# A change to a kernel

A Trainium2 kernel in raw Bass. Each change is traced through the code before it is run; then its result is given, and at the end why.

## The inputs

From the reference program:

~~~python
kernel_name = 'mk_audio_tower_d2_tok_audfeat512_r4_ba1c73'
~~~

The reference program's inputs, by name, type and shape:

~~~text
x: float32 [32, 750, 64]
L0_tok_W: float32 [1024, 128]
L0_tok_b: float32 [128]
L0_tok_gamma: float32 [128]
L0_tok_beta: float32 [128]
L0_attn_A_log: float32 [128, 16]
L0_attn_ln_gamma: float32 [128]
L0_attn_ln_beta: float32 [128]
L0_attn_delta_W: float32 [128, 1]
L0_attn_delta_b: float32 [1]
L0_attn_B_W: float32 [128, 2048]
L0_attn_B_b: float32 [2048]
L0_attn_C_W: float32 [128, 2048]
L0_attn_C_b: float32 [2048]
L0_attn_D_W: float32 [128, 128]
L0_attn_D_b: float32 [128]
L0_attn_D_scale: float32 [128]
L0_attn_key_W: float32 [128, 64]
L0_attn_key_b: float32 [64]
L0_attn_recall_W: float32 [64, 128]
L0_attn_recall_b: float32 [128]
L0_attn_gate_W: float32 [128, 1]
L0_attn_gate_b: float32 [1]
L0_attn_M: float32 [64, 64]
L0_ffn_w_gating: float32 [128, 6]
L0_ffn_gamma: float32 [128]
L0_ffn_w1: float32 [6, 128, 512]
L0_ffn_w2: float32 [6, 512, 128]
L1_attn_qkv_w: float32 [384, 128]
L1_attn_qkv_b: float32 [384]
L1_attn_rpb: float32 [16, 13]
L1_attn_proj_w: float32 [128, 128]
L1_attn_proj_b: float32 [128]
L1_ffn_router_w: float32 [11, 128]
L1_ffn_W1: float32 [6, 128, 341]
L1_ffn_b1: float32 [6, 341]
L1_ffn_W2: float32 [6, 341, 128]
L1_ffn_b2: float32 [6, 128]
~~~

## The kernel

This version passes the check below. Parts that the changes do not touch are left out, as marked.

~~~python
import math
from contextlib import ExitStack
import concourse.bass as bass
from concourse import mybir
def audio_tower(nc, t, out):
    f32 = mybir.dt.float32
    f32r = mybir.dt.float32r
    ALU = mybir.AluOpType
    ACT = mybir.ActivationFunctionType
    AX = mybir.AxisListType.X
    B, L, D = out.shape
    CB = 4
    NCH = B // CB
    NP = NCH // 2
    CT = CB * L
    TOK = B * L
    G = L + 1
    NS = 16
    NE = 6
# ... lines 20 to 23 left out
    NR = -(-NE * (FF - FT * D) // D)
    NU = NE + 1
    NT1 = NE * FT + NR
    K = 7
# ... lines 28 to 30 left out
    LG0 = 400
    TS = 128
    NTILE = (TOK + NE * (TS - 1)) // TS
    NTILE += NTILE % 2
    NTHR = -(-TOK // TS)
# ... lines 36 to 41 stand in the diff
    NH = NCH // HB
    names = [("tok_b", 1), ("ln_gamma", 1), ("ln_beta", 1), ("D_b", 1), ("D_scale", 1),
             ("recall_b", 1), ("ffn_gamma", 1), ("qkv_b", 3), ("A_log", NS), ("B_b", NS),
# ... lines 45 to 50 left out
    with ctx:
        def sb(name, shape, dt=f32):
            return ctx.enter_context(nc.sbuf_tensor("s_" + name, shape, dt))
        def sem(name):
            return ctx.enter_context(nc.semaphore(name))
        xfm = sb("xfm", [128, TOK])
        xnfm = sb("xnfm", [128, TOK])
        H = sb("H", [L, B, D])
# ... lines 59 to 62 left out
        w_D = sb("w_D", [128, 128])
        w_mem = sb("w_mem", [128, 128])
# ... lines 65 to 70 stand in the diff
        rs2 = sb("rs2", [L, 2, 2, CB])
        rstd, rstd2 = rs2[:, :, 0], rs2[:, :, 1]
# ... lines 73 to 84 left out
        gate = sb("gate", [L, B])
        LS = -(-L // 16) * 16
        slot = sb("slot", [LS, B], mybir.dt.uint32)
        R_COLS = 10 * TOK + 1
        R = sb("R", [128, R_COLS])
        psum = ctx.enter_context(nc.psum_tensor("psum", [128, 8, 512], f32))
# ... lines 91 to 93 left out
        XROWS = EMPTY + (NTILE - TOK // TS) * TS
        x_sorted = nc.dram_tensor("x_sorted", (XROWS + (LS - L) * B, XD), f32, kind="Internal").ap()
        y_rows = nc.dram_tensor("y_rows", (TOK + XROWS, D), f32, kind="Internal").ap()
        taken = [0]
        def fresh():
            taken[0] = 0
        def take(*shape, parts=128):
            n = 1
            for s in shape:
                n *= s
            view = R[0:parts, taken[0]:taken[0] + n]
            taken[0] += n
            assert taken[0] <= R_COLS
            if len(shape) > 1:
                ax = "abcd"[:len(shape)]
                view = view.rearrange("p (" + " ".join(ax) + ") -> p " + " ".join(ax),
                                      **{x: s for x, s in zip(ax, shape)})
            return view
        def bank(b, parts=128, n=CT):
# ... lines 113 to 116 left out
        stage_done = sem("stage_done")
# ... lines 118 to 124 left out
        def wait_apart(eng, s, value):
            eng.wait_ge(s, value)
            if not isinstance(value, int):
                eng.sem_inc(apart, 1)
        class Tally:
            def __init__(self, eng, s):
                self.eng, self.sem, self.base, self.n = eng, s, 0, 0
            def add(self, ins):
                self.n += 1
                return ins.then_inc(self.sem, 1)
            def wait(self, apart=False):
                (wait_apart(self.eng, self.sem, self.base + self.n) if apart
                 else self.eng.wait_ge(self.sem, self.base + self.n))
            def loop(self, trips, per):
                start = self.base + self.n
                with self.eng.Fori(0, trips) as i:
                    self.base, self.n = start + i * per, 0
                    yield i
                    assert self.n == per, (self.n, per)
# ... lines 144 to 150 stand in the diff
            return tile[:, bass.ds(c * CB, CB), :]
        def col(name, k=0):
            return cols[:, at[name] + k:at[name] + k + 1]
        class Norm:
            def __init__(self, tag, n, second=False):
                self.n = n
                self.var_ready = sem(tag + "_var_ready")
                self.rstd_ready = sem(tag + "_rstd_ready")
# ... lines 159 to 161 left out
                self.xT_ready = sem(tag + "_xT_ready")
                self.xT_free = sem(tag + "_xT_free")
        def norm_stats(dve, nm, step, src, u, two=False):
            for j in range(CB):
                step.add(dve.bn_stats(stat[:, u, j, :], src[:, j, :]))
            step.wait(True)
            for j in range(CB):
                ins = dve.bn_aggr(mv[:, u, j, :], stat[:, u, j, :])
            if two:
                step.add(ins)
                step.wait(True)
                var = mv[:, u, :, 1]
                step.add(dve.tensor_scalar(pa2[:, u, 0, :], var, EPS, None, ALU.add))
                step.add(dve.tensor_scalar(pa2[:, u, 1, :], var, 1.0 + EPS, EPS * EPS, ALU.mult, ALU.add))
                step.wait()
                step.add(dve.reciprocal(inv2[:, :], pa2[:, u, 0, :]))
                step.wait()
                ins = dve.tensor_tensor(pa2[:, u, 1, :], pa2[:, u, 1, :], inv2[:, :], ALU.mult)
            ins.then_inc(nm.var_ready, 1)
        def norm_pool(pool, nm, step, u, c, ready, two):
            if two:
                wait_apart(pool, nm.xs1_ready, c + 1)
                last = pool.tensor_tensor(rs2[:, u], pa2[:, u], mhalf2[:, :, :], ALU.pow)
            else:
                step.add(pool.tensor_scalar(pa[:, u, :], mv[:, u, :, 1], 1.0, EPS, ALU.mult, ALU.add))
                step.wait()
                last = pool.tensor_tensor(rstd[:, u, :], pa[:, u, :], mhalf, ALU.pow)
            last.then_inc(ready, 1)
        def norm_apply(dve, nm, u, c, two=False):
            dve.wait_ge(nm.xT_ready, nm.n * (c + 1))
            if two:
                dve.wait_ge(nm.xs1_ready, c + 1)
            for j in range(CB):
                ins = dve.tensor_scalar(xs[:, u, j, :], H[:, bass.ds(c * CB + j, 1), :].rearrange("p a d -> p (a d)"),
                                        mv[:, u, j, 0:1], rstd[:, u, j:j + 1], ALU.subtract, ALU.mult)
            ins.then_inc(nm.xs_ready, 1)
        def norm_second(act, nm, u, c, keep=None):
            wait_apart(act, nm.xs_ready, c + 1)
            if keep is None:
                wait_apart(act, nm.xT_ready, nm.n * (c + 1))
# ... lines 202 to 207 left out
        def norm_transposes(pe, nm, u, c, banks):
            for w in range(nm.n):
                if w:
                    pe.wait_ge(nm.xs1_ready, c + 3)
                else:
                    pe.wait_ge(nm.xs_ready, c + 1)
                pe.wait_ge(nm.xT_free, nm.n * c + w + 1)
                b = banks[w if nm.n == 2 else u]
                for j in range(CB):
                    ins = pe.transpose(psum[:, b, j * L:(j + 1) * L], (xs1 if w else xs)[:, u, j, :], ident[0:L, 0:L])
                ins.then_inc(nm.xT_ready, 1)
        def norm_copies(act, nm, u, c, banks, scale=None, bias=None, dst=xfm, hi=None):
            for w in range(nm.n):
                wait_apart(act, nm.xT_ready, 2 * nm.n + nm.n * c + w + 1)
                b = banks[w if nm.n == 2 else u]
                if w == 0:
                    if nm.n == 1 and hi is not None:
                        ins = act.activation(fm(hi, u), bank(b), ACT.Copy)
                    else:
                        ins = act.activation(dst[:, u] if dst is lgx else fm(dst, c), bank(b), ACT.Copy)
                else:
                    act.activation(fm(hi, c), bank(b), ACT.Identity, scale=scale, bias=bias)
                    ins = act.activation(fm(xnfm, c), bank(b), ACT.Identity, scale=scale, bias=bias)
                ins.then_inc(nm.xT_free, 1)
# ... lines 232 to 300 left out
        r1 = take(B, parts=L)
        r2 = take(B, parts=L)
        r3 = take(B, parts=L)
# ... lines 304 to 311 left out
        before = take(L, parts=L)
        ones = take(L, parts=L)
        sign = take(NE, parts=L)
        first_n = take(NE, parts=L)
        token = take(B, XD - D, parts=L)
        thr = take(NE, NTHR, parts=1)
        tile_no = take(NTILE, parts=1)
        tile_at = take(NTILE, NE, parts=1)
        tile_rest = take(NTILE, parts=1)
# ... lines 321 to 335 stand in the diff
        tile_ready, slot_ready, id_ready = sem("tile_ready"), sem("slot_ready"), sem("id_ready")
        NSL = 4
        assert NTILE % NSL == 0
        w1 = take(NSL, HID)
        w2 = take(NE, HT, D)
# ... lines 341 to 347 stand in the diff
        seen_mm = sem("seen_mm")
        xt_ready = [sem("xt_ready0"), sem("xt_ready1")]
        xT_mm = sem("xT_mm")
        xeT_ready = sem("xeT_ready")
        h_mm = sem("h_mm")
        hid_ready = sem("hid_ready")
        o_mm = sem("o_mm")
# ... lines 355 to 365 stand in the diff
        W_AT = R_COLS - B * D - W_COLS
        taken[0] = W_AT
# ... lines 368 to 377 left out
        b2T = take(NE)
        pwT = take(NE, NPART, parts=CB)
# ... lines 380 to 387 stand in the diff
        P_hi, P_lo = (x[0:OH, 2 * CT:4 * CT].rearrange("p (u t) -> p u t", u=2) for x in (xn_hi, xn_lo))
        spread_r = xn_hi[0:OH, 4 * CT:4 * CT + K * D].rearrange("p (o d) -> p o d", o=K)
        spread_ready, P_hi_ready = sem("spread_ready"), sem("P_hi_ready")
        pv = take(2, CT)
# ... lines 392 to 398 stand in the diff
        prod_r, S_mm, S_ready = sem("at_prod"), sem("S_mm"), sem("S_ready")
        ST_ready, sub_done, exp_done, P_ready = sem("ST_ready"), sem("sub_done"), sem("exp_done"), sem("P_ready")
# ... lines 401 to 407 left out
        facc = take(CT)
        ftmp = take(3, CT)
        def product_slot(c, o):
            if o == 0:
# ... lines 412 to 418 stand in the diff
        zs = take(8, parts=CB)
        euler = take(1, parts=CB)
# ... lines 421 to 423 left out
        ewp = take(NE, NPART, parts=CB)
        ewr = take(NE, parts=CB)
# ... lines 426 to 431 stand in the diff
        srep_ready, lgt_mm, rt_max, rt_exp = sem("srep_ready"), sem("lgt_mm"), sem("rt_max"), sem("rt_exp")
        wc_ready = sem("wc_ready")
        ew_mm, ew_ready, og_scaled = sem("ew_mm"), sem("ew_ready"), sem("og_scaled")
# ... lines 435 to 451 left out
        def unit_out(eng, f, e):
            if e == NE:
                eng.wait_ge(fr_out, f + 1)
            else:
                eng.wait_ge(fo_free, f * NE + e + 1)
# ... lines 457 to 461 left out
        def _(sp):
# ... lines 463 to 495 left out
                              (tile_at, "tile_at"), (tile_rest, "tile_rest")):
# ... lines 497 to 499 left out
            for dst, name in ((w_qkv, "w_qkv"), (w_proj, "w_proj"), (sel, "sel"), (spread, "spread"),
                              (rpb_w, "rpb_w"), (posc, "posc")):
                sp.dma_start(dst, t[name]).then_inc(wE_ready, 16)
# ... lines 503 to 505 left out
            sp.wait_ge(tile_ready, 2)
            x_at = [sp.alloc_register("x_at0"), sp.alloc_register("x_at1")]
            w_at = [sp.alloc_register("w_at%d" % s) for s in range(NSL)]
            def load_rows(t_, u):
                sp.reg_load(x_at[u], tile_x[0:1, bass.ds(t_, 1)])
                rows_from(t_, u)
            def rows_from(t_, u):
# ... lines 513 to 554 stand in the diff
            with sp.Fori(0, NP - 1) as i:
                for u in range(2):
# ... lines 557 to 564 left out
            sp.wait_ge(out_done[0], 16 * (NP + 1))
            sp.wait_ge(out_done[1], 16 * (NP + CB))
        @block.gpsimd
        def _(pool):
# ... lines 569 to 583 left out
            def rstd_stream(c):
                pool.wait_ge(nA.var_ready, c + 1)
                norm_pool(pool, nA, step, c % 2, c, nA.rstd_ready, True)
            def split_x(c):
                pool.wait_ge(nA.xT_free, 2 + 2 * c + 2)
# ... lines 589 to 612 left out
            def rstd_c(c):
                pool.wait_ge(nC.var_ready, c + 1)
                norm_pool(pool, nC, step, c % 2, c, nC.rstd_ready, True)
            def scatter(i, lo, hi):
                for b in range(i * BP + lo, i * BP + hi):
                    pool.indirect_dma_start(x_sorted, bass.IndirectOffsetOnAxis(ap=slot[:, b:b + 1], axis=0),
                                            XN[:, b, :], None)\
                        .then_inc(scat_first if i < NP - 1 else scat_last, 16)
# ... lines 621 to 628 left out
            for i in range(NP):
                pool.wait_ge(nC.xs1_ready, 2 + 2 * i + 2)
                pool.wait_ge(slot_ready, i + 1)
                if i < NP - 1:
# ... lines 633 to 635 left out
                    if i < NP - 2:
                        rstd_c(2 * i + 4)
# ... lines 638 to 651 stand in the diff
                g = f * NU + e
                if e == 1:
# ... lines 654 to 661 left out
            def rstd_e(c):
                u = 1 - c % 2
                pool.wait_ge(nE.var_ready, c + 1)
                step.add(pool.tensor_scalar(pa[:, u, :], mv[:, u, :, 1], 1.0, EPS, ALU.mult, ALU.add))
                step.add(pool.tensor_scalar(nmean[:, u, :], mv[:, u, :, 0], -1.0, 0.0, ALU.mult, ALU.add))
                step.wait()
                step.add(pool.tensor_tensor(rstd[:, u, :], pa[:, u, :], mhalf, ALU.pow))
                step.wait()
                pool.tensor_tensor(nmr[:, u, :], nmean[:, u, :], rstd[:, u, :], ALU.mult).then_inc(nE.rstd_ready, 1)
            def rstd_f(c):
                u = c % 2
                pool.wait_ge(nF.var_ready, c + 1)
# ... lines 674 to 678 left out
                pool.tensor_tensor(nmr[:, u, :], nmean[:, u, :], rstd[:, u, :], ALU.mult).then_inc(nF.rstd_ready, 1)
            def projection_bias(c):
                pool.wait_ge(nE.xs_ready, c + 1)
                h = seqs(H, c)
                pool.tensor_tensor(h, h, rows[0:L, 2:3, :].to_broadcast([L, CB, D]), ALU.add).then_inc(bias_added, 1)
# ... lines 684 to 686 left out
            def weighted_sum(c, after_second):
                for o in range(1, K):
# ... lines 689 to 691 left out
                    pool.tensor_tensor(pv[:, c % 2], pv[:, c % 2], product_slot(c, o), ALU.add).then_inc(pv_add, 1)
                    if o == 2:
# ... lines 694 to 700 stand in the diff
                    projection_bias(c - 1)
                if c + 1 < NCH:
                    rstd_e(c + 1)
# ... lines 704 to 718 left out
        def _(act):
# ... lines 720 to 724 left out
            act.sem_inc(y_fm_ready, 2)
            act.sem_inc(nA.xT_free, 2)
            def load_table(func, k):
                act.activation(unused[:, k:k + 1], ident[:, 0:1], func)
# ... lines 729 to 734 left out
            def embed_norm(c):
                u = c % 2
                act.wait_ge(nA0[1], c + 1)
                if c >= 2:
                    act.wait_ge(nA.var_ready, c - 1)
# ... lines 740 to 752 left out
            def first_minus(lo, hi):
                a, b = lo * CT, hi * CT
                act.wait_ge(delta_act, 2 * hi)
                return act.activation(ea[:, a:b], dl[:, 1 + a:1 + b], ACT.Exp, scale=A_neg[:, 0:1])
            def first_plus(lo, hi):
                a, b = lo * CT, hi * CT
                act.wait_ge(delta_act, 2 * hi)
                return act.activation(ra[:, 0, a:b], dl[:, a:b], ACT.Exp, scale=A_pos[:, 0:1])
            act.sem_inc(nA.xs1_ready, 2)
# ... lines 762 to 830 left out
            first_plus(NP, NCH).then_inc(ra_ready, 1)
# ... lines 832 to 850 left out
            act.sem_inc(nC.xT_free, 2)
# ... lines 852 to 861 left out
            act.sem_inc(nC.xs1_ready, 2)
# ... lines 863 to 871 left out
                    stream_row(c)
# ... lines 873 to 878 stand in the diff
                act.wait_ge(o_mm, t + 1)
                act.wait_ge(h_mm, t + 3)
                act.activation(hid[:, u].rearrange("p j t -> p (j t)"), psum[:, 2 + u, 0:HID], ACT.Gelu)\
                    .then_inc(hid_ready, 1)
            def rows_out(t, s, stored=None):
                if stored is not None:
                    act.wait_ge(ot_stored[s], stored)
                act.wait_ge(o_mm, t + 3)
                act.activation(ot[:, s], psum[:, 6 + s % 2, 0:D], ACT.Copy).then_inc(ot_ready, 1)
            gelu(0, 0)
            gelu(1, 1)
            for s in range(NSL):
                rows_out(s, s)
                gelu(s + 2, s % 2)
            with act.Fori(1, NTILE // NSL - 1) as i:
                for s in range(NSL):
# ... lines 895 to 911 stand in the diff
                act.wait_ge(nE.xT_ready, c + 1)
                for j in range(CB):
                    ins = act.activation(xs[:, u, j, :], H[:, c * CB + j, :], ACT.Identity,
                                         scale=rstd[:, u, j:j + 1], bias=nmr[:, u, j:j + 1])
                ins.then_inc(nE.xs_ready, 1)
            def rows_scaled(c):
                if c >= NCH:
                    return
                act.wait_ge(og_ready[c % 2], 16 * (c // 2) + 16)
# ... lines 921 to 928 stand in the diff
                if not 0 <= f < NCH:
                    return
                for layer, e, j in FFN[lo:hi]:
# ... lines 932 to 955 left out
            def qkv_out(c):
                for k, b in enumerate(qkv_banks(c)):
                    act.wait_ge(qkv_mm, c * 3 + k + 1)
                    act.activation(qkv[:, c % 2, k], bank(b), ACT.Identity,
                                   bias=qb if k == 0 else col("qkv_b", k),
                                   scale=SCALE if k == 0 else 1.0).then_inc(qkv_ready, 1)
            def scores_out(c):
                act.wait_ge(S_mm, 4 * (c + 1))
                act.activation(S_fm, bank(3, OH), ACT.Identity, bias=col("rpb_mid")[0:OH], scale=1.0).then_inc(S_ready, 1)
# ... lines 965 to 971 left out
            def normed_f(c):
                u = c % 2
                act.wait_ge(nF.rstd_ready, c + 1)
                act.wait_ge(nF.xT_ready, c + 1)
                for j in range(CB):
                    ins = act.activation(xs[:, u, j, :], H[:, c * CB + j, :], ACT.Identity,
                                         scale=rstd[:, u, j:j + 1], bias=nmr[:, u, j:j + 1])
                ins.then_inc(nF.xs_ready, 1)
# ... lines 980 to 996 stand in the diff
                gelus(c - 2, 14, 16)
# ... lines 998 to 1003 left out
                if c <= NCH:
                    normed_f(c - 1)
# ... lines 1006 to 1012 stand in the diff
                    rest_out(c - 2)
# ... lines 1014 to 1022 left out
        def _(dve):
# ... lines 1024 to 1061 left out
            def stream_moments(c):
# ... lines 1063 to 1073 left out
                dve.tensor_tensor(pa2[:, u, 1, :], pa2[:, u, 1, :], inv2[:, :], ALU.mult).then_inc(nA.var_ready, 1)
            def stream_norm(c):
                dve.wait_ge(nA.rstd_ready, c + 1)
# ... lines 1077 to 1086 left out
            def memory_weight():
                dve.wait_ge(prep_mm, 1)
                dve.tensor_copy(MR[:, :], psum[0:64, 7, 0:D]).then_inc(prep_cp, 1)
            def memory_bias():
                dve.wait_ge(prep_mm, 2)
                step.add(dve.tensor_copy(w_mem[:, :], psum[:, 7, 0:D]))
                dve.tensor_tensor(mem_b[:, :], psum[:, 7, D:D + 1], col("recall_b"), ALU.add).then_inc(prep_read, 1)
# ... lines 1094 to 1199 left out
            dve.sem_inc(hm_free, 2)
            dve.sem_inc(cT_free, 2)
            dve.sem_inc(id_ready, 2)
            dve.sem_inc(lg_free, 2)
            def memory_read(c):
# ... lines 1205 to 1211 left out
                dve.sem_inc(hm_free, 1)
                dve.tensor_tensor(cF[:, u], cF[:, u], fm(Y, c), ALU.add).then_inc(cF_ready, 1)
            def stream_sum(c):
# ... lines 1215 to 1219 left out
                dve.sem_inc(cT_free, 1)
# ... lines 1221 to 1225 left out
            def normed(c):
                dve.wait_ge(nC.rstd_ready, c + 1)
# ... lines 1228 to 1232 left out
            def tt(o, a, b, op):
                step.add(dve.tensor_tensor(o, a, b, op))
                step.wait()
            order = prio[0:L, 0:NE].rearrange("p (o e) -> p o e", o=1)
            def choose(i):
# ... lines 1238 to 1244 left out
                dve.sem_inc(lg_free, 2)
# ... lines 1246 to 1254 left out
                step.add(dve.tensor_tensor(ohS, oh8, by_expert(sign), ALU.mult))
            def place(i):
# ... lines 1257 to 1262 stand in the diff
                tt(rank, rank, ohS, ALU.mult)
# ... lines 1264 to 1316 stand in the diff
                step.add(dve.tensor_reduce(r1, ex, AX, ALU.max))
                tt(cand.rearrange("p (i k) e -> p i k e", i=NP), ex.rearrange("p (i k) e -> p i k e", i=NP),
                   ohE.rearrange("p i e k -> p i k e"), ALU.mult)
                tt(cand, ex, cand, ALU.subtract)
            def gate_ratio():
# ... lines 1322 to 1325 left out
                tt(r3, r3, r4, ALU.mult)
                tt(r3, r3, r1, ALU.add)
            def gate_scale():
                step.add(dve.tensor_scalar(r3, r3, 1e-9, None, ALU.add))
# ... lines 1330 to 1338 stand in the diff
            memory_read(0)
            memory_read(1)
            onto_stream(0)
            onto_stream(1)
            for i in range(NP):
# ... lines 1344 to 1353 left out
                if i == NP - 1:
                    dve.tensor_tensor(lg, lg, by_seq(r1, B), ALU.subtract).then_inc(rt_a, 1)
# ... lines 1356 to 1360 left out
            def tile_in(t, u):
                dve.wait_ge(xT_mm, t + 3)
                dve.tensor_copy(ids[:, bass.ds(t, 1)], xt[:, u, D:D + 1]).then_inc(id_ready, 1)
                dve.wait_ge(h_mm, t + 1)
                dve.tensor_scalar(xeT[:, u], psum[:, u, 0:TS], col("ffn_gamma"), None, ALU.mult).then_inc(xeT_ready, 1)
            tile_in(0, 0)
            tile_in(1, 1)
            gate_shares()
            tile_in(2, 0)
# ... lines 1370 to 1392 stand in the diff
            def per_head(x):
                return x.rearrange("p j (h o) -> p j h o", o=1).to_broadcast([L, CB, HEADS, K])
            def both_ends(x3, first, apart, step_l):
# ... lines 1396 to 1431 left out
            def weigh_rest(f, half):
# ... lines 1433 to 1436 left out
                r3 = fr[:, r].rearrange("p r (j l) -> p (r j) l", j=CB)
                w = wr[:, r].rearrange("p r (j o) -> p (r j) o", o=1).to_broadcast([D, RH * CB, L])
                dve.tensor_tensor(r3, r3, w, ALU.mult).then_inc(fr_weighed, 1)
            def store_chunk(g):
# ... lines 1441 to 1444 left out
                dve.tensor_tensor(fo[:, g % 2], bank_tm(7), seqs(H, g), ALU.add).then_inc(out_ready, 1)
# ... lines 1446 to 1471 left out
            def scores_less_max(c):
# ... lines 1473 to 1478 left out
                dve.tensor_tensor(p4, s4, per_head(mx[:, u]), ALU.subtract).then_inc(sub_done, 1)
# ... lines 1480 to 1488 left out
            def split_stream(c):
                dve.wait_ge(nF.xT_free, c + 3)
# ... lines 1491 to 1505 left out
            def router_rest(f):
                step.add(dve.scalar_tensor_tensor(zz[3], zz[2], -3e38, zz[0], ALU.mult, ALU.add))
                step.wait()
                dve.tensor_reduce(s1[3], zz[3], AX, ALU.max).then_inc(rt_max, 1)
# ... lines 1510 to 1526 left out
            def expert_weights(f):
# ... lines 1528 to 1534 left out
                dve.tensor_reduce(wr, wrt, AX, ALU.add).then_inc(ew_ready, 1)
                dve.wait_ge(ew_ready, f + 1)
            def offset(c, o):
                dve.wait_ge(pb_mm, c * K + o + 1)
                if c and o >= 3:
                    dve.wait_ge(pv_add, c * (K - 1) + o - 2)
# ... lines 1541 to 1557 stand in the diff
                tail = 0 <= f < NCH
                if 0 <= f - 1:
# ... lines 1560 to 1606 left out
        def _(pe):
            pe.sem_inc(y_mm, 2)
            pe.sem_inc(yT_ready, 2)
            pe.sem_inc(nA.xT_ready, 4)
            pe.sem_inc(yT_free, 2)
# ... lines 1612 to 1633 left out
            def delta(c):
                pe.wait_ge(nA.xT_free, 2 + 2 * c + 2)
# ... lines 1636 to 1789 left out
            def tile_in(t, u):
                pe.wait_ge(xt_ready[u], 8 * (t - u) + 16)
                pe.transpose(psum[:, u, 0:TS], xt[:, u, 0:D], ident[:, :]).then_inc(xT_mm, 1)
            e_new = [pe.alloc_register("e_new0"), pe.alloc_register("e_new1")]
# ... lines 1794 to 1798 left out
            def expert(reg):
                return pe.snap(reg, min_val=0, max_val=NE - 1)
# ... lines 1801 to 1809 left out
            def layer2(t, u, e):
                pe.wait_ge(hid_ready, t + 3)
                pe.wait_ge(ot_ready, t + 1)
                for j in range(HT):
                    ins = pe.matmul(psum[:, 6 + u, 0:D], hid[:, u, j], w2[:, bass.ds(e, 1), j].rearrange("p a d -> p (a d)"),
                                    start=(j == 0), stop=(j == HT - 1))
                ins.then_inc(o_mm, 1)
            pe.wait_ge(tile_ready, 2)
            for s in (xT_mm, h_mm, o_mm):
                pe.sem_inc(s, 2)
            def moe_step(t, s, more=True):
                u = s % 2
                layer1(t, s)
                if more:
                    next_expert(t + 1, 1 - u)
                    tile_in(t + 1, 1 - u)
                layer2(t - 1, 1 - u, expert(e_old[1 - u] if more else e_new[1 - u]))
            pe.wait_ge(cnt_read, NP + 1)
# ... lines 1828 to 1837 left out
            moe_step(2, 2)
            moe_step(3, 3)
            pe.wait_ge(tile_ready, 4)
# ... lines 1841 to 1861 stand in the diff
                    return
                for layer, e, j in FFN[lo:hi]:
# ... lines 1864 to 1908 left out
            def qkv_of(c):
                pe.wait_ge(nE.xT_free, c + 3)
# ... lines 1911 to 1952 left out
            def spread_out(c, o):
                if o == 0:
# ... lines 1955 to 1957 left out
                    if c:
                        pe.wait_ge(nF.var_ready, c)
# ... lines 1960 to 1966 left out
            def router_logits(f):
                pe.wait_ge(srep_ready, f + 1)
                pe.matmul(psum[0:CB, 5, 448:448 + NPART], srep, smallw[:, NE:NE + NPART], start=True, stop=True)\
                    .then_inc(lgt_mm, 1)
            def router_spread(f):
# ... lines 1972 to 1981 stand in the diff
            for o in range(K):
                spread_out(0, o)
                keep_busy(1, 2 * L)
# ... lines 1985 to 2043 left out
def kernel(**inp):
# ... lines 2045 to 2048 left out
    B, S, C = a["x"].shape
    L = (S - 16) // 8 + 1
    G, D, CB, NS, NE, K, HEADS = L + 1, 128, 4, 16, 6, 7, 16
# ... lines 2052 to 2079 left out
    TOK = B * L
    NTILE = (TOK + NE * 127) // 128
    NTILE += NTILE % 2
    NTHR = -(-TOK // 128)
    RX = TOK + 128
    spare = NTILE - TOK // 128
    XROWS = NE // 2 * RX + spare * 128
# ... lines 2087 to 2101 left out
    t["tile_no"] = np.arange(NTILE).astype(f)[None]
    t["tile_at"] = (np.where(s > 0, low, low + RX - 128)[None] - empty[:, None]
                    + 128 * s[None] * np.arange(NTILE)[:, None]).astype(f)[None]
# ... lines 2105 to 2128 left out
    first = np.clip(pos - K // 2, 0, L - K) - pos + K - 1
# ... lines 2130 to 2134 left out
    NR = -(-NE * FREST // D)
    lie = np.arange(NE * FREST)
    r1, r2, rb = np.zeros((D, NR * D), f), np.zeros((NR * D, D), f), np.zeros(NR * D, f)
# ... lines 2138 to 2147 left out
    parts = [(6,), (5, 1), (4, 2), (4, 1, 1), (3, 3), (3, 2, 1), (3, 1, 1, 1), (2, 2, 2), (2, 2, 1, 1),
             (2, 1, 1, 1, 1), (1, 1, 1, 1, 1, 1)]
# ... lines 2150 to 2163 left out
~~~

## The check

Each version is built for the chip and then run in the instruction-level simulator with its race detector on. The run must end, and the outputs must be finite and agree with the reference within bounds. A version can fail by a data race, a semaphore race, a deadlock, NaN or inf, wrong values, a read of memory that it has not written, or a refusal by the build. The simulator fills memory that was never written with NaN and refuses most reads of bytes that still belong to an earlier tile.

## Change 1, to the kernel above

~~~diff
--- before.py
+++ after.py
@@ -36,6 +36,8 @@
     N_SEEN = (B - 2 * CB) * L
     N_LOOSE = (NE * (TS - 1) - N_SEEN % TS) // TS * TS + N_SEEN % TS
     NFULL = (N_SEEN - N_LOOSE) // TS // 4 * 4
+    N_HEAD = NFULL + NE
+    assert NFULL >= (2 * CT + NE * (TS - 1)) // TS
     SCALE = float(D // HEADS) ** -0.5
     EPS = 1e-5
     HB = 2
@@ -65,6 +67,7 @@
         MR = sb("MR", [64, 128])
         keyb = sb("keyb", [64, 1])
         unused = sb("unused", [128, 2])
+        qb = unused[:, 1:2]
         mem_b = sb("mem_b", [128, 1])
         stat = sb("stat", [L, 2, CB, 6])
         mv = sb("mv", [L, 2, CB, 2])
@@ -144,7 +147,7 @@
                 self.base, self.n = start + trips * per, 0
         def stage_end(eng, k):
             eng.drain().then_inc(stage_done, 1)
-            eng.wait_ge(stage_done, 4 * (k - 3))
+            eng.wait_ge(stage_done, 4 * (k - 4))
         def fm(tile, c):
             return tile[:, bass.ds(c * CT, CT)]
         def seqs(tile, c):
@@ -321,15 +324,18 @@
         over = take(NE, NTHR, parts=1)
         n_tiles = take(NE, parts=1)
         n_listed = take(NE, parts=1)
-        start = take(2, 1 + NE, parts=1)
-        listed = take(1 + NE, parts=1)
-        shift = take(NE, parts=1)
-        t_cmp = take(NTILE, NE + 1, parts=1)
-        t_oh = take(NTILE, NE, parts=1)
+        start = take(2, 1 + 2 * NE, parts=1)
+        listed = take(1 + 2 * NE, parts=1)
+        shift = take(2, NE, parts=1)
+        head_n = take(NE, parts=1)
+        part_n = take(2, NE, parts=1)
+        first_k = take(2, NE, parts=1)
+        t_cmp = take(NTILE, 2 * NE + 1, parts=1)
+        t_oh = take(NTILE, 2 * NE, parts=1)
+        t_from = take(NTILE, 2 * NE, parts=1)
         t_exp = take(NTILE, parts=1)
         t_off = take(NTILE, parts=1)
         tile_x = take(NTILE, parts=1).bitcast(mybir.dt.int32)
-        ids = take(NTILE).bitcast(mybir.dt.uint32)
         tile_e = sb("tile_e", [1, NTILE], mybir.dt.int32)
         rt_const, token_ready, ones_ready = sem("rt_const"), sem("token_ready"), sem("ones_ready")
         cnt_mm, cum_ready, cnt_read = sem("cnt_mm"), sem("cum_ready"), sem("cnt_read")
@@ -341,7 +347,9 @@
         XN = take(B, XD, parts=LS)
         xt = take(2, XD)
         xeT = take(2, TS)
+        ot_at = taken[0]
         ot = take(NSL, D)
+        ids = take(NTILE).bitcast(mybir.dt.uint32)
         w1_ready = [sem("w1_ready%d" % s) for s in range(NSL)]
         w2_ready = sem("w2_ready")
         scat_first, scat_last = sem("scat_first"), sem("scat_last")
@@ -355,11 +363,11 @@
         ot_ready = sem("ot_ready")
         ot_stored = [sem("ot_stored%d" % s) for s in range(NSL)]
         og_ready = [sem("og_ready0"), sem("og_ready1")]
-        og_rest = sem("og_rest")
         d_end = taken[0]
         fresh()
         hid = take(2, HT, TS)
         assert taken[0] <= 6 * CT
+        hid_end = taken[0]
         taken[0] = R_COLS - B * D
         OG = take(B, D, parts=L)
         W_COLS = 3 * D + D + K * 2 * HEADS + K * D + OH + CT + 2 * NT1 * D + NR + NR * NE + NE + NE * NPART + NE * CB + D
@@ -380,8 +388,10 @@
         diag = take(NE, CB, parts=CB)
         ones4 = take(D, parts=CB)
         assert d_end <= W_AT and taken[0] == W_AT + W_COLS
-        fresh()
+        taken[0] = d_end
         qkv = take(2, 3, CT)
+        assert taken[0] <= W_AT
+        taken[0] = hid_end
         prod = take(K, CT)
         S_fm = take(CT, parts=OH)
         P_tm = take(2, CB, OH, parts=L)
@@ -392,7 +402,6 @@
         pv_t = take(2, CT)
         mx = take(2, CB, HEADS, parts=L)
         sm = take(2, CB, HEADS, parts=L)
-        qb = take(1)
         nE = Norm("e", 1)
         wE_ready, qb_ready = sem("wE_ready"), sem("qb_ready")
         qkv_mm, qkv_ready = sem("qkv_mm"), sem("qkv_ready")
@@ -412,7 +421,7 @@
                 return pv[:, c % 2]
             return xnfm[:, o * CT:(o + 1) * CT] if c == 0 else pv_t[:, o % 2]
         def qkv_banks(c):
-            return (0, 1, 4) if c == 1 else (6, 7, 3)
+            return ((4, 0, 1), (0, 1, 4))[c] if c < 2 else (6, 7, 3)
         fo = take(2, CB, D, parts=L)
         srep = take(CB)
         z = take(8, 16, parts=CB)
@@ -426,6 +435,7 @@
         ewd = take(NE, CB, parts=CB)
         ew = take(NE, CB)
         assert taken[0] <= W_AT
+        assert taken[0] <= ot_at
         nF = Norm("f", 1)
         wF_ready = sem("wF_ready")
         v1_hi_ready, v1_split, xf_split = sem("v1_hi_ready"), sem("v1_split"), sem("xf_split")
@@ -513,42 +523,50 @@
                 sp.wait_ge(id_ready, t_ + 1)
                 sp.dma_start(xt[:, u], x_sorted[bass.ds(sp.snap(x_at[u], min_val=0, max_val=XROWS - TS), TS)])\
                     .then_inc(xt_ready[u], 16)
-            def load_w1(t_, s):
+            def load_w1(t_, s, first=False):
                 sp.reg_load(w_at[s], tile_e[0:1, bass.ds(t_, 1)])
-                if not isinstance(t_, int):
+                if not first:
                     sp.wait_ge(h_mm, t_ - 1)
                 sp.dma_start(w1[:, s], t["w1"][:, bass.ds(sp.snap(w_at[s], min_val=0, max_val=NE - 1), 1)]
                              .rearrange("p a h -> p (a h)")).then_inc(w1_ready[s], 16)
             for s in range(2):
-                load_w1(s, s)
+                load_w1(s, s, True)
             for u in range(2):
                 sp.reg_load(x_at[u], tile_x[0:1, u:u + 1])
             sp.wait_ge(scat_first, 16 * (B - BP))
             for u in range(2):
                 rows_from(u, u)
             for s in range(2, NSL):
-                load_w1(s, s)
+                load_w1(s, s, True)
             with sp.Fori(0, NFULL // NSL - 1) as i:
                 for s in range(NSL):
                     load_rows(i * NSL + 2 + s, s % 2)
                     load_w1(i * NSL + 4 + s, s)
             sp.wait_ge(tile_ready, 4)
             sp.wait_ge(scat_last, 16 * BP)
-            with sp.Fori(NFULL // NSL - 1, NTILE // NSL - 1) as i:
+            with sp.Fori(NFULL // NSL - 1, NTILE // NSL - 2) as i:
                 for s in range(NSL):
                     load_rows(i * NSL + 2 + s, s % 2)
                     load_w1(i * NSL + 4 + s, s)
+            def load_expert_rows(c):
+                sp.dma_start(seqs(OG, c), y_rows[c * CT:(c + 1) * CT].rearrange("(b l) d -> l b d", l=L))\
+                    .then_inc(og_ready[c % 2], 16)
+            assert NTILE - NSL - 2 + 1 >= N_HEAD
+            for s in range(NSL):
+                load_rows(NTILE - NSL - 2 + s, s % 2)
+                load_w1(NTILE - NSL + s, s)
+                if s == 1:
+                    for r in range(NSL):
+                        sp.wait_ge(ot_stored[r], 16 * len(range(r, N_HEAD, NSL)))
+                    load_expert_rows(0)
+                    load_expert_rows(1)
             for u in range(2):
                 load_rows(NTILE - 2 + u, u)
             for s in range(NSL):
                 sp.wait_ge(ot_stored[s], 16 * (NTILE // NSL))
-            for c in range(NCH):
-                if c >= 2:
-                    sp.wait_ge(og_ready[c % 2], 16 * (c // 2))
-                n = 2 * L if c == 0 else CT
-                sp.dma_start(OG[:, c * CB:c * CB + n // L, :],
-                             y_rows[c * CT:c * CT + n].rearrange("(b l) d -> l b d", l=L))\
-                    .then_inc(og_ready[c % 2], 16)
+            for c in range(2, NCH):
+                sp.wait_ge(og_ready[c % 2], 16 * (c // 2))
+                load_expert_rows(c)
             def store_rows(j):
                 sp.wait_ge(out_ready, NCH + j)
                 sp.dma_start(out[(NCH - 1) * CB + j], fo[:, 1, j, :]).then_inc(out_done[1], 16)
@@ -638,14 +656,13 @@
                 else:
                     scatter(i, 0, BP)
             for n in range(NTILE):
+                if n == NTILE - 6:
+                    pool.wait_ge(nE.var_ready, 1)
+                    norm_pool(pool, nE, step, 1, 0, nE.rstd_ready, False)
                 pool.wait_ge(id_ready, 2 + n + 1)
                 pool.wait_ge(ot_ready, n + 3)
                 pool.indirect_dma_start(y_rows, bass.IndirectOffsetOnAxis(ap=ids[:, n:n + 1], axis=0),
                                         ot[:, n % NSL], None).then_inc(ot_stored[n % NSL], 16)
-            for s in range(NSL):
-                pool.wait_ge(ot_stored[s], 16 * (NTILE // NSL))
-            pool.sem_inc(stage_done, 1)
-            pool.wait_ge(stage_done, 4)
             def add_expert(f, e):
                 if not 0 <= f < NCH:
                     return
@@ -694,7 +711,6 @@
                         after_second()
             step.add(pool.memset(euler, math.e))
             step.wait()
-            rstd_e(0)
             for c in range(NCH + 2):
                 add_expert(c - 3, NE)
                 if 2 <= c <= NCH:
@@ -873,6 +889,9 @@
             act.wait_ge(rt_a, 1)
             act.activation(ex, lg, ACT.Exp).then_inc(rt_b, 1)
             load_table(ACT.Gelu, 0)
+            act.mul(qb, col("qkv_b"), SCALE).then_inc(qb_ready, 1)
+            act.wait_ge(qb_ready, 1)
+            act.sem_inc(nE.xT_free, 2)
             act.sem_inc(hid_ready, 2)
             act.sem_inc(ot_ready, 2)
             def gelu(t, u):
@@ -895,17 +914,6 @@
                     rows_out(i * NSL + s, s, i * 16)
                     gelu(i * NSL + s + 2, s % 2)
             last = NTILE - NSL
-            for s in range(NSL):
-                rows_out(last + s, s, 4 * last)
-                if s < 2:
-                    gelu(last + s + 2, s)
-            for s in range(NSL):
-                act.wait_ge(ot_stored[s], 16 * (NTILE // NSL))
-            act.dma_start(OG[:, 2:CB, :], y_rows[2 * L:CT].rearrange("(b l) d -> l b d", l=L)).then_inc(og_rest, 16)
-            stage_end(act, 4)
-            act.sem_inc(nE.xT_free, 2)
-            act.mul(qb, col("qkv_b"), SCALE).then_inc(qb_ready, 1)
-            act.wait_ge(qb_ready, 1)
             def normed_e(c):
                 u = 1 - c % 2
                 act.wait_ge(nE.rstd_ready, c + 1)
@@ -921,8 +929,6 @@
                 for j in range(c * CB, (c + 1) * CB):
                     ins = act.activation(OG[:, j, :], OG[:, j, :], ACT.Copy, scale=gate[:, j:j + 1])
                 ins.then_inc(og_scaled, 1)
-            normed_e(0)
-            norm_copies(act, nE, 1, 0, (7, 7))
             act.sem_inc(nF.xT_free, 2)
             act.sem_inc(f_free, 2)
             def gelus(f, lo, hi):
@@ -980,17 +986,24 @@
             def shares_out(c):
                 act.wait_ge(PT_ready, c + 1)
                 act.activation(P_hi[:, c % 2], bank(3, OH), ACT.Copy).then_inc(P_hi_ready, 1)
+            rows_out(last, 0, 4 * last)
+            norm_copies(act, nE, 1, 0, (5, 5))
+            gelu(last + 2, 0)
+            rows_out(last + 1, 1, 4 * last)
             qkv_out(0)
+            gelu(last + 3, 1)
+            rows_out(last + 2, 2, 4 * last)
+            rows_out(last + 3, 3, 4 * last)
             act.wait_ge(wF_ready, 8 * 16)
             act.activation(spread_r, spread, ACT.Copy).then_inc(spread_ready, 1)
             act.activation(v1_hi[:, :, :], v1, ACT.Copy).then_inc(v1_hi_ready, 1)
-            rows_scaled(2)
             scores_out(0)
             exponential(0)
             normed_e(1)
             norm_copies(act, nE, 0, 1, (7, 7))
             shares_out(0)
             qkv_out(1)
+            rows_scaled(2)
             for c in range(1, NCH + 2):
                 if 2 <= c < NCH:
                     qkv_out(c)
@@ -1006,7 +1019,7 @@
                     norm_copies(act, nF, (c - 1) % 2, c - 1, (5, 5), hi=xn_hi)
                 if c < NCH:
                     shares_out(c)
-                    load_table(ACT.Gelu, 1)
+                    load_table(ACT.Gelu, 0)
                 if c == 1:
                     normed_e(2)
                 if c >= NCH:
@@ -1257,6 +1270,11 @@
                 cum8 = cum[:, bass.ds(i, 1)].rearrange("p a e k -> p (a e) k")
                 dve.wait_ge(cum_ready, i + 1)
                 dve.wait_ge(cnt_mm, i + 1)
+                if i == 1:
+                    step.add(dve.tensor_tensor(over, per_thr(psum[0:1, 0, LG0:LG0 + NE]), thr, ALU.is_gt))
+                    step.wait()
+                    step.add(dve.tensor_reduce(head_n, over, AX, ALU.add))
+                    step.wait()
                 dve.tensor_tensor(rank, cum8, by_expert(psum[0:L, 0, LG0:LG0 + NE]), ALU.add).then_inc(cnt_read, 1)
                 dve.wait_ge(cnt_read, i + 1)
                 step.wait()
@@ -1264,53 +1282,61 @@
                 step.add(dve.tensor_reduce(r2[:, 0:BP], rank.rearrange("p e k -> p k e"), AX, ALU.add))
                 step.wait()
                 dve.tensor_copy(slot[0:L, bass.ds(i * BP, BP)], r2[:, 0:BP]).then_inc(slot_ready, 1)
-            def tile_list(lo, hi, counted, listed_n=None):
-                n, k = hi - lo, int(listed_n is not None)
+            def per_thr(x):
+                return x.rearrange("p (e o) -> p e o", o=1).to_broadcast([1, NE, NTHR])
+            def tile_list(lo, hi, k):
+                n = hi - lo
                 first = start[:, k, :]
-                def per_tile(x, m=NE):
+                def per_tile(x, m):
                     return x.rearrange("p (o e) -> p o e", o=1).to_broadcast([1, n, m])
-                count = counted.rearrange("p (e o) -> p e o", o=1).to_broadcast([1, NE, NTHR])
-                if listed_n is None:
-                    step.add(dve.scalar_tensor_tensor(over, count, -float(TS - 1), thr, ALU.add, ALU.is_gt))
-                else:
-                    dve.tensor_tensor(over, count, thr, ALU.is_gt).then_inc(cnt_read, 1)
-                    dve.wait_ge(cnt_read, NP + 1)
-                step.wait()
-                step.add(dve.tensor_reduce(n_tiles, over, AX, ALU.add))
-                step.wait()
-                if listed_n is not None:
-                    tt(n_tiles, n_tiles, listed_n, ALU.subtract)
-                step.add(dve.tensor_tensor_scan(first[:, 1:1 + NE], ones[0:1, 0:NE], n_tiles, float(lo),
-                                                ALU.mult, ALU.add))
-                step.wait()
-                if listed_n is None:
-                    step.add(dve.tensor_tensor(shift, sign[0:1], first[:, 0:NE], ALU.mult))
-                else:
-                    tt(shift, first[:, 0:NE], listed_n, ALU.subtract)
-                    step.add(dve.tensor_tensor(shift, sign[0:1], shift, ALU.mult))
-                c, oh = t_cmp[:, lo:hi, :], t_oh[:, lo:hi, :]
-                tt(c, tile_no[:, lo:hi].rearrange("p (t o) -> p t o", o=1).to_broadcast([1, n, NE + 1]),
-                   per_tile(first, NE + 1), ALU.is_ge)
-                step.add(dve.tensor_reduce(t_exp[:, lo:hi], c[:, :, 1:NE], AX, ALU.add))
-                step.add(dve.tensor_tensor(oh, c[:, :, 0:NE], c[:, :, 1:NE + 1], ALU.subtract))
-                step.add(dve.scalar_tensor_tensor(tile_at[:, lo:hi, :], per_tile(shift), -float(TS),
-                                                  tile_at[:, lo:hi, :], ALU.mult, ALU.add))
-                step.wait()
-                dve.tensor_copy(tile_e[:, lo:hi], t_exp[:, lo:hi]).then_inc(tile_ready, 1)
-                tt(oh, oh, tile_at[:, lo:hi, :], ALU.mult)
+                step.add(dve.tensor_tensor_scan(first[:, 1:1 + 2 * NE], ones[0:1, 0:2 * NE],
+                                                part_n.rearrange("p a e -> p (a e)"), float(lo), ALU.mult, ALU.add))
+                step.wait()
+                tt(shift, first[:, 0:2 * NE].rearrange("p (a e) -> p a e", a=2), first_k, ALU.subtract)
+                step.add(dve.tensor_tensor(shift, sign[0:1].rearrange("p (o e) -> p o e", o=1).to_broadcast([1, 2, NE]),
+                                           shift, ALU.mult))
+                c, oh, at_ = t_cmp[:, lo:hi, :], t_oh[:, lo:hi, :], t_from[:, lo:hi, :]
+                tt(c, tile_no[:, lo:hi].rearrange("p (t o) -> p t o", o=1).to_broadcast([1, n, 2 * NE + 1]),
+                   per_tile(first, 2 * NE + 1), ALU.is_ge)
+                step.add(dve.tensor_reduce(t_exp[:, lo:hi], c[:, :, 1:2 * NE], AX, ALU.add))
+                step.add(dve.tensor_tensor(oh, c[:, :, 0:2 * NE], c[:, :, 1:2 * NE + 1], ALU.subtract))
+                for a in range(2):
+                    step.add(dve.scalar_tensor_tensor(at_[:, :, a * NE:(a + 1) * NE], per_tile(shift[:, a], NE), -float(TS),
+                                                      tile_at[:, lo:hi, :], ALU.mult, ALU.add))
+                step.wait()
+                dve.scalar_tensor_tensor(tile_e[:, lo:hi], c[:, :, NE:NE + 1].rearrange("p t o -> p (t o)"), -float(NE),
+                                         t_exp[:, lo:hi], ALU.mult, ALU.add).then_inc(tile_ready, 1)
+                tt(oh, oh, at_, ALU.mult)
                 step.add(dve.tensor_reduce(t_off[:, lo:hi], oh, AX, ALU.add))
                 step.wait()
                 dve.tensor_tensor(tile_x[:, lo:hi], t_off[:, lo:hi], tile_rest[:, lo:hi], ALU.add)\
                     .then_inc(tile_ready, 1)
             def full_tiles():
                 dve.wait_ge(seen_mm, 1)
-                tile_list(0, NFULL, psum[0:1, 2, 0:NE])
+                step.add(dve.scalar_tensor_tensor(over, per_thr(psum[0:1, 2, 0:NE]), -float(TS - 1), thr,
+                                                  ALU.add, ALU.is_gt))
+                step.wait()
+                step.add(dve.tensor_reduce(n_tiles, over, AX, ALU.add))
+                step.wait()
+                tt(part_n[:, 0], n_tiles, head_n, ALU.min)
+                step.add(dve.tensor_copy(first_k[:, 1], part_n[:, 0]))
+                tt(part_n[:, 1], n_tiles, part_n[:, 0], ALU.subtract)
+                tile_list(0, NFULL, 0)
                 step.add(dve.tensor_scalar(listed, start[:, 0, :], float(NFULL), None, ALU.min))
                 step.wait()
-                step.add(dve.tensor_tensor(n_listed, listed[:, 1:1 + NE], listed[:, 0:NE], ALU.subtract))
+                tt(part_n, listed[:, 1:1 + 2 * NE].rearrange("p (a e) -> p a e", a=2),
+                   listed[:, 0:2 * NE].rearrange("p (a e) -> p a e", a=2), ALU.subtract)
+                tt(n_listed, part_n[:, 0], part_n[:, 1], ALU.add)
             def other_tiles():
                 dve.wait_ge(cnt_mm, NP + 1)
-                tile_list(NFULL, NTILE, psum[0:1, 0, LG0:LG0 + NE], n_listed)
+                dve.tensor_tensor(over, per_thr(psum[0:1, 0, LG0:LG0 + NE]), thr, ALU.is_gt).then_inc(cnt_read, 1)
+                dve.wait_ge(cnt_read, NP + 1)
+                step.add(dve.tensor_reduce(n_tiles, over, AX, ALU.add))
+                tt(first_k[:, 1], head_n, n_listed, ALU.max)
+                step.add(dve.tensor_copy(first_k[:, 0], n_listed))
+                tt(part_n[:, 0], first_k[:, 1], n_listed, ALU.subtract)
+                tt(part_n[:, 1], n_tiles, first_k[:, 1], ALU.subtract)
+                tile_list(NFULL, NTILE, 1)
             def gate_shares():
                 dve.wait_ge(rt_b, 1)
                 step.add(dve.tensor_reduce(r2, ex, AX, ALU.add))
@@ -1330,9 +1356,10 @@
                 step.wait()
                 step.add(dve.reciprocal(r3, r3))
                 step.wait()
-                dve.tensor_tensor(gate[:, :], r1, r3, ALU.mult)
+                tt(gate[:, :], r1, r3, ALU.mult)
             step.add(dve.memset(ones, 1.0))
             step.add(dve.memset(start[:, 0, 0:1], 0.0))
+            step.add(dve.memset(first_k[:, 0], 0.0))
             step.add(dve.memset(start[:, 1, 0:1], float(NFULL)))
             step.wait()
             dve.sem_inc(ones_ready, 1)
@@ -1370,23 +1397,33 @@
             gate_ratio()
             tile_in(3, 1)
             gate_scale()
-            with dve.Fori(2, NTILE // 2) as i:
+            with dve.Fori(2, NTILE // 2 - 2) as i:
                 for u in range(2):
                     tile_in(i * 2 + u, u)
-            stage_end(dve, 4)
+            def early_rows(c):
+                dve.wait_ge(og_ready[c], 16)
+                for j in range(c * CB, (c + 1) * CB):
+                    step.add(dve.scalar_tensor_tensor(H[:, j, :], OG[:, j, :], gate[:, j:j + 1], H[:, j, :],
+                                                      ALU.mult, ALU.add))
+                step.wait()
+            def expert_stats(c):
+                norm_stats(dve, nE, step, seqs(H, c), 1 - c % 2)
             def first_experts(c):
-                if c >= 2:
-                    dve.wait_ge(og_scaled, c - 1)
-                    step.add(dve.tensor_tensor(seqs(H, c), seqs(OG, c), seqs(H, c), ALU.add))
-                else:
-                    dve.wait_ge(og_ready[c], 16)
-                    for j in range(c * CB, (c + 1) * CB):
-                        if j == 2:
-                            dve.wait_ge(og_rest, 16)
-                        step.add(dve.scalar_tensor_tensor(H[:, j, :], OG[:, j, :], gate[:, j:j + 1], H[:, j, :],
-                                                          ALU.mult, ALU.add))
-                step.wait()
-                norm_stats(dve, nE, step, seqs(H, c), 1 - c % 2)
+                dve.wait_ge(og_scaled, c - 1)
+                step.add(dve.tensor_tensor(seqs(H, c), seqs(OG, c), seqs(H, c), ALU.add))
+                step.wait()
+                expert_stats(c)
+            t0 = NTILE - NSL
+            early_rows(0)
+            tile_in(t0, 0)
+            expert_stats(0)
+            tile_in(t0 + 1, 1)
+            dve.wait_ge(nE.rstd_ready, 1)
+            norm_apply(dve, nE, 1, 0)
+            tile_in(t0 + 2, 0)
+            early_rows(1)
+            tile_in(t0 + 3, 1)
+            expert_stats(1)
             for u in range(2):
                 dve.sem_inc(out_done[u], 16)
             E0, E1 = K // 2, L - K // 2
@@ -1541,17 +1578,15 @@
                 for dst, a, b in windowed(c % 2, o, bank(6 + o % 2), 2, product_slot(c, o)):
                     ins = dve.tensor_tensor(dst, a, b, ALU.mult)
                 ins.then_inc(pb_free, 1)
-            first_experts(0)
-            first_experts(1)
             score_products(0)
             dve.wait_ge(v1_hi_ready, 1)
             dve.tensor_tensor(v1_lo[:, :, :], v1, v1_hi[:, :, :].bitcast(f32), ALU.subtract).then_inc(v1_split, 1)
             scores_less_max(0)
             shares(0)
-            first_experts(2)
             shares_rest(0)
             for o in range(K):
                 offset(0, o)
+            first_experts(2)
             score_products(1)
             for c in range(1, NCH + 2):
                 f, att = c - 1, c < NCH
@@ -1841,21 +1876,10 @@
             with pe.Fori(1, NTILE // NSL - 1) as i:
                 for s in range(NSL):
                     moe_step(i * NSL + s, s)
-            for s in range(NSL):
-                moe_step(NTILE - NSL + s, s, s + 1 < NSL)
-            layer2(NTILE - 1, 1, expert(e_new[1]))
             def keep_busy(n, cols=CT):
                 for _ in range(n):
                     pe.matmul(bank(2)[:, 0:cols], w_proj, w_qkv.rearrange("p k d -> p (k d)")[:, 0:cols],
                               start=True, stop=True)
-            pe.drain().then_inc(stage_done, 1)
-            pe.wait_ge(wE_ready, 6 * 16)
-            keep_busy(11)
-            pe.wait_ge(stage_done, 4)
-            pe.wait_ge(og_ready[0], 16)
-            keep_busy(9)
-            pe.sem_inc(nE.xT_ready, 2)
-            norm_transposes(pe, nE, 1, 0, (7, 7))
             pe.sem_inc(nF.xT_ready, 2)
             def ffn(f, lo, hi):
                 if not 0 <= f < NCH:
@@ -1972,10 +1996,20 @@
                 pe.wait_ge(wc_ready, f + 1)
                 pe.matmul(psum[:, 5, 464:464 + NE * CB], ones4, ewd.rearrange("p e b -> p (e b)"),
                           start=True, stop=True).then_inc(ew_mm, 1)
+            t0 = NTILE - NSL
+            pe.sem_inc(nE.xT_ready, 2)
+            moe_step(t0, 0)
+            moe_step(t0 + 1, 1)
+            norm_transposes(pe, nE, 1, 0, (5, 5))
+            moe_step(t0 + 2, 2)
+            pe.wait_ge(wE_ready, 6 * 16)
             qkv_of(0)
+            moe_step(t0 + 3, 3, False)
+            layer2(NTILE - 1, 1, expert(e_new[1]))
             scores(0)
             scores_tm(0)
             keep_busy(6)
+            pe.wait_ge(ot_ready, NTILE + 2)
             norm_transposes(pe, nE, 0, 1, (7, 7))
             shares_fm(0)
             qkv_of(1)
~~~

### Trace

1. Hunks in order.
- N_HEAD = NFULL + NE and an assert on NFULL.
- `qb` moves to `unused[:, 1:2]`.
- `stage_end` waits one round fewer.
- The tile list buffers double to 2·NE entries, and `ids` moves behind `ot`.
- `og_rest` goes and `hid_end` appears. `qkv` moves to `d_end`, and `prod` and what follows start at `hid_end`, bounded by `ot_at`.
- `qkv_banks(0)` becomes (4, 0, 1).
- SP: `first` flag, last four tiles unrolled, chunks 0 and 1 of `y_rows` loaded early.
- Pool: `norm_pool` for nE before store NTILE-6; the barrier goes.
- ACT: tail outputs mixed with nE copies and `qkv_out(0)`; Gelu table reload uses column 0.
- DVE: `head_n`, new `tile_list`, gate wait, and `early_rows`, stats and norm mixed into the last four `tile_in`.
- PE: the tail mixed with `norm_transposes` into bank 5 and `qkv_of(0)`.

2. Tile lists. Does every token of chunks 0 and 1 lie in the first N_HEAD tiles? `place(1)` reads the count that it adds to the ranks of block 1, i.e. the count of block 0, 2·CT tokens. `head_n` is its ceiling in tiles, and the sum is at most (2·CT + 762)//128, which the new assert bounds by NFULL. The first list takes min(n_tiles, head_n), so all of these are listed. An expert's seen full tiles miss at most one head tile, giving at most NE leftovers, which stand first in the second list. N_HEAD = NFULL + 6 covers them. Parts in both lists are contiguous: `first_k[:, 1]` is max(head_n, n_listed). This closes.

3. Index arithmetic. `t_exp` sums c[1 : 12], giving 0..11; `-NE * c[NE]` folds 6..11 to 0..5. A tile past the end gives 11 - 6 = 5, a legal expert. `ones[0:1, 0:12]` lies inside `take(L)` if L ≥ 12, which the one-tile-per-sequence layout makes likely. `first_k[:, 0]` is zeroed before use, `start` heads are set. The new `tt` sequences each wait on `step`. This closes.

4. SP early wait, a deadlock? SP waits for the store of tile N_HEAD-1 after issuing row loads up to NTILE-5. `layer2(t)` sits in `moe_step(t+1)`, behind PE's `tile_in(t+2)`, so the store of tile t needs row load t+2. N_HEAD = NTILE-5 would need load NTILE-4, not yet issued, and the assert permits it. But NFULL is a multiple of 4 by `// 4 * 4` and NTILE by `assert NTILE % NSL == 0`, so N_HEAD = NTILE-5 would need NTILE - NFULL = 11, impossible. The largest is NTILE-6, last head tile NTILE-7, needing load NTILE-5. It has been issued. No deadlock here.

5. Pool holds store NTILE-6 until `nE.var_ready` 1. DVE needs `og_ready[0]` (stores up to NTILE-7) and `tile_in(t0)`, t0 = NTILE-4, needing PE's transpose of t0 in `moe_step(NTILE-5)`. ACT's rows_out for NTILE-6 and NTILE-5 wait on stores NTILE-10 and NTILE-9, both issued. No cycle. `norm_apply` waits `nE.xT_ready` 1, met by PE's `sem_inc(nE.xT_ready, 2)` before `moe_step(t0, 0)`.

6. `ot_stored[r]` counts: each slot's next store is issued only after `rows_out` waited for the previous one, so one DMA per slot is in flight and multiples of 16 are exact, as the Trainium skill's DMA page asks (one semaphore per in-flight slot). `load_w1` with a Python integer now waits on `h_mm` unless `first`. This closes.

7. Bank 5 for nE chunk 0: the expert loop uses banks 0/1 (transposes), 2/3 (hidden), 6/7 (outputs). Bank 5 is free of these, and bank 4 too.

8. `qkv_of(0)` writes banks 4, 0, 1. PE order:
 `moe_step(t0 + 2, 2)`, `pe.wait_ge(wE_ready, 6 * 16)`, `qkv_of(0)`, `moe_step(t0 + 3, 3, False)`.
 In `moe_step(t0+2, 2)`, u = 0 and `more` is True, so `tile_in(t+1, 1-u)` is `tile_in(t0+3, 1)`: `pe.transpose(psum[:, 1, 0:TS], xt[:, 1, 0:D], ...)`. Bank 1 then holds the last tile's transpose. Its reader is DVE's `tile_in(t0 + 3, 1)`: `dve.tensor_scalar(xeT[:, 1], psum[:, 1, 0:TS], ...)`.
 Bank 0 is safe if `layer1(t0+2)` waits for its `xeT`, because that follows DVE's read of bank 0.

9. Is DVE's read of bank 1 ordered before the third qkv matmul group? PE's visible waits between the transpose and that write:
 - `layer2(t0+1)`: `hid_ready` t0+4, i.e. gelu(t0+1), and `ot_ready` t0+2, i.e. rows_out(t0-1). Both come from ACT and concern earlier tiles.
 - `wE_ready`: DMAs of weights.
 - `qkv_of(0)`: `nE.xT_free` 3, from 2 preset plus ACT's `norm_copies(act, nE, 1, 0, (5, 5))`. ACT reaches it after rows_out(last, 0), which needs layer2(t0) and store t0-4. Its `nE.xT_ready` 3 comes from PE's transposes, behind DVE's `norm_apply`.
 DVE's order is `norm_apply`, `tile_in(t0 + 2, 0)`, `early_rows(1)`, `tile_in(t0 + 3, 1)`. Everything above reaches at most `tile_in(t0+2)`. The semaphore that shows bank 1 read is `xeT_ready` at t0+4, whose natural waiter, `layer1(t0+3)`, comes after `qkv_of(0)`.

10. Could another chain close it? `qkv_ready` comes from ACT after the matmuls. `nE.var_ready` 2 comes after DVE's tile_in(t0+3), but a wait for chunk 0 would ask for 1. The rest of `qkv_of` is left out and unchanged; formerly a removed barrier stood before chunk 0 and its banks were 6, 7, 3, so a wait on the last tile's transpose had no purpose. The printed lines show no order.

11. Can the two overlap in time? DVE first does `early_rows(1)`: a wait on `og_ready[1]`, four operations over 128 columns and a step wait. PE does a few `layer2` matmuls, then qkv. PE reaching bank 1 first is plausible. The Trainium skill on PSUM says a TensorE write and a VectorE read in one bank and quadrant must be kept apart by semaphore, otherwise a collision with wrong data. Here the write may also replace the operand that the last tile needs.

12. Space reuse: `prod` starts at `hid_end`, and may lie over D-stage buffers. DVE's `score_products(0)` comes after `qkv_out(0)`, while PE may still run layer1 and layer2 of the last tile on `w1`/`w2`. Whether the columns overlap, and what `score_products` waits for, is left out. `qkv` at `d_end` does not overlap `hid`, `w1`, `w2` or `xt`. `ids` and `ot` lie past `ot_at`, so the final stores are safe.

13. Weighing: lists, head count, waits of SP and Pool close. What stays open is bank 1: `qkv_of(0)` may write it while DVE has yet to read the last tile's transpose, with no printed wait between. The forecast is a data race on PSUM bank 1, with a possible second one over `w1`/`w2`. The remaining doubt is the unseen body of `qkv_of`.

Verdict before the run: it fails with a data race (chance of passing: 30 in 100).

### Result

The version failed with a data race.

~~~text
PsumBankConflict: PSUM bank conflict (core 0): DVE READ(psum) and the earlier PE WRITE(psum) both use PSUM bank 1, partitions 0-31, and nothing orders them: the earlier instruction is PE instruction #1378 and engine DVE is only synchronized with PE instructions through #1371.
Prior Instruction I-6877 :  PE Matmult out=[dt.float32@psum_set+512:[[4096, 128], [1, 368]]] in=[dt.float32@s_xfm_set:[[2944, 128], [1, 368]], dt.float32@s_R_set+19141:[[29441, 128], [1, 128]]] start_tensor_calc=True stop_tensor_calc=True tile_size=(128, 128) tile_position=(0, 0)  update:S[qkv_mm]++1
Current Instruction I-4106 : DVE TensorScalarPtr wait:S[h_mm]>=28 out=[dt.float32@s_R_set+15213:[[29441, 128], [1, 128]]] in=[dt.float32@psum_set+512:[[4096, 128], [1, 128]], dt.float32@s_cols_set+6:[[73, 128], [1, 1]]] op0=AluOpType.mult reverse0=False op1=AluOpType.bypass reverse1=False apply_transpose=False is_tensor_scalar_addr=False is_scalar_tensor_tensor=False is_tensor_tensor_scan=False negate_second_output=False  update:S[xeT_ready]++1
~~~

## Trying a fix

Steps 8 and 9 found this fault. PE instruction #1378 is the third matmul of `qkv_of(0)`, into bank 1; the DVE read with `h_mm` >= 28 is `tile_in(t0 + 3, 1)`, tile 27. DVE knows PE only through #1371. The third entry of `(4, 0, 1)` needs a free bank.

~~~diff
--- before.py
+++ after.py
@@ -422,5 +422,5 @@
             return xnfm[:, o * CT:(o + 1) * CT] if c == 0 else pv_t[:, o % 2]
         def qkv_banks(c):
-            return ((4, 0, 1), (0, 1, 4))[c] if c < 2 else (6, 7, 3)
+            return ((4, 0, 5), (0, 1, 4))[c] if c < 2 else (6, 7, 3)
         fo = take(2, CB, D, parts=L)
         srep = take(CB)
~~~

Bank 5 holds only the nE transposes of chunk 0, and `qkv_of(0)` waits for `nE.xT_free` 3, after ACT's last read of them. The next printed use of bank 5, the nF transposes, follows ACT's `qkv_out(0)`. Bank 1 is next written by `qkv_of(1)`, behind the last `layer1`. The left-out bank of `scores_tm` and faults hidden behind the first, such as reused columns of `R`, remain the risk. Chance of passing: 66 in 100.

The patched version passed the check.

The pass confirms that bank 5 removes the conflict on bank 1 and that no other race shows, `scores_tm` included. The wait in the last `layer1` is left out, but for bank 1 before `qkv_of(1)` the printed lines give an order by themselves: PE's nE transposes of chunk 1 need ACT's `normed_e(1)`, which needs Pool's `rstd_e(1)`, which waits for `nE.var_ready` 2, and DVE raises that in `expert_stats(1)`, after `tile_in(t0 + 3, 1)`. The patch cures the fault, adds no wait and keeps the whole change, the mixing of `qkv_of(0)` with the last tiles included. The patched version was not run on a chip.

## Why change 1 failed

The rule that decides the case is the checker's: two engines that use one PSUM bank on the same partitions need an order between them. No wait printed ahead of the third qkv group depends on DVE's read. The earlier kernel was protected by banks (6, 7, 3) for chunk 0 and by the stage barrier.

A chip would be at risk too: the Trainium skill's PSUM page says that a TensorE write and a VectorE read of one bank and quadrant at once raise an error, and that the read mostly gets wrong data. A write that came before the read would also replace the last tile's operand (not run).

The trace in hindsight. The forecast was right, for the real cause: steps 8 and 9 decided it. The message's wait gives NTILE = 28 and its column count CT = 368, hence L = 92, which makes step 3's guessed `ones[0:1, 0:12]` safe. With the row of `xfm` giving TOK = 2944, NFULL is 12 and N_HEAD 18, so the bounds of steps 4 and 5 hold with room. Step 8's bank 0 and step 10 rested on unseen bodies of `layer1` and `qkv_of`; the message confirms step 10. Step 12's doubt over `w1`/`w2` lies in lines the repair leaves alone; the patched version passed, so the simulator finds no race there, with the ordering lines not printed.

To carry over. When a phase is moved in between the last trips of a double-buffered loop, list for each PSUM bank it writes the prefetched tile still in it, and find the wait, direct or through a chain of semaphores, showing that tile's reader is done before the new write, not after it. Where there is none, add one or take a bank whose last reader an existing wait already covers.
